# Pool queue: a cap on the indirect DMAs in flight, for the per-chunk gathers and the row scatters

A Trainium2 kernel in raw Bass, reviewed for correctness before it was run.

## The reference

~~~python
import numpy as np
import jax
import jax.numpy as jnp
def _softmax(x, axis=-1):
    return jax.nn.softmax(x, axis=axis)
def _gelu(x):
    return jax.nn.gelu(x, approximate=True)
def _silu(x):
    return jax.nn.silu(x)
def _sigmoid(x):
    return jax.nn.sigmoid(x)
def _layernorm(x, axis=-1, eps=1e-05):
    m = jnp.mean(x, axis=axis, keepdims=True)
    v = jnp.var(x, axis=axis, keepdims=True)
    return (x - m) / jnp.sqrt(v + eps)
def _scatter_add(tgt, idx, src, axis=0):
    return tgt.at[idx].add(src)
def _segment_sum(src, seg, n):
    return jax.ops.segment_sum(src, seg, n)
kernel_name = 'mk_gnn_resnorm_d2_gnn_r8_65776c'
def setup_inputs(seed: int=0):
    np.random.seed(seed)
    _w = jnp.asarray
    def _rec_inputs():
        import jax
        import jax.numpy as jnp
        _gk = jax.random.key(seed)
        x = -0.0003713 + 1 * jax.random.normal(jax.random.fold_in(_gk, 1), (6250, 128), jnp.float32)
        src = jax.random.randint(jax.random.fold_in(_gk, 2), (100000,), 0, 6250, jnp.int32)
        dst = jnp.minimum((6250 * jax.random.uniform(jax.random.fold_in(_gk, 3), (100000,)) ** 2.0).astype(jnp.int32), 49999)
        _o = jnp.argsort(dst, stable=True)
        src = src[_o]
        dst = dst[_o]
        edge_attr_128 = 2.93046e-05 + 1.00006 * jax.random.normal(jax.random.fold_in(_gk, 11), (100000, 128), jnp.float32)
        edge_attr_16 = 0.000268479 + 0.999861 * jax.random.normal(jax.random.fold_in(_gk, 12), (100000, 16), jnp.float32)
        edge_weight = jax.random.uniform(jax.random.fold_in(_gk, 14), (100000,), jnp.float32, 0.0, 9.99999)
        return (x, src, dst, edge_attr_128, edge_attr_16, edge_weight)
    x, src, dst, edge_attr_128, edge_attr_16, edge_weight = _rec_inputs()
    def _L0_gnn_setup():
        import jax, jax.numpy as jnp
        import numpy as np
        N_NODES = 12500
        N_EDGES = 80000
        HIDDEN = 128
        FILTERS = 128
        RADIAL = 50
        CUTOFF = 10.0
        def _linear_params(key, d_in, d_out):
            kw, kb = jax.random.split(key)
            bound = 1.0 / np.sqrt(d_in)
            W = jax.random.uniform(kw, (d_in, d_out), jnp.float32, -bound, bound)
            b = jax.random.uniform(kb, (d_out,), jnp.float32, -bound, bound)
            return (W, b)
        def _gaussian_smearing(d):
            offsets = jnp.linspace(0.0, CUTOFF, RADIAL, dtype=d.dtype)
            coeff = -0.5 / (offsets[1] - offsets[0]) ** 2
            diff = d[:, None] - offsets[None, :]
            return jnp.exp(coeff * diff * diff)
        key = jax.random.key(seed)
        ks = jax.random.split(key, 12)
        x = jax.random.normal(ks[0], (N_NODES, HIDDEN), jnp.float32)
        edge_index = jax.random.randint(ks[1], (2, N_EDGES), 0, N_NODES, jnp.int64 if jax.config.jax_enable_x64 else jnp.int32)
        edge_attr = jax.random.normal(ks[2], (N_EDGES, 16), jnp.float32)
        distances = jax.random.uniform(ks[3], (N_EDGES,), jnp.float32, 0.0, CUTOFF)
        Wm1, bm1 = _linear_params(ks[4], 2 * HIDDEN + RADIAL, FILTERS)
        Wm2, bm2 = _linear_params(ks[5], FILTERS, FILTERS)
        Wm3, bm3 = _linear_params(ks[6], FILTERS, HIDDEN)
        Wu1, bu1 = _linear_params(ks[7], 2 * HIDDEN, HIDDEN)
        Wu2, bu2 = _linear_params(ks[8], HIDDEN, HIDDEN)
        Wi1, bi1 = _linear_params(ks[9], HIDDEN, HIDDEN)
        Wi2, bi2 = _linear_params(ks[10], HIDDEN, HIDDEN)
        return {'x': x, 'edge_index': edge_index, 'edge_attr': edge_attr, 'distances': distances, 'Wm1': Wm1, 'bm1': bm1, 'Wm2': Wm2, 'bm2': bm2, 'Wm3': Wm3, 'bm3': bm3, 'Wu1': Wu1, 'bu1': bu1, 'Wu2': Wu2, 'bu2': bu2, 'Wi1': Wi1, 'bi1': bi1, 'Wi2': Wi2, 'bi2': bi2}
    _L0_gnn_all = _L0_gnn_setup()
    _L0_gnn_in = {k: v for k, v in _L0_gnn_all.items() if k in ('Wm1', 'bm1', 'Wm2', 'bm2', 'Wm3', 'bm3', 'Wu1', 'bu1', 'Wu2', 'bu2', 'Wi1', 'bi1', 'Wi2', 'bi2')}
    del _L0_gnn_all
    def _L1_gnn_setup():
        import jax, jax.numpy as jnp
        import numpy as np
        C = 1.0
        MIN_NORM = 1e-15
        BALL_EPS = 0.004
        def _norm(v):
            return jnp.maximum(jnp.linalg.norm(v, axis=-1, keepdims=True), MIN_NORM)
        def artanh(y):
            return jnp.arctanh(jnp.clip(y, -1.0 + 1e-07, 1.0 - 1e-07))
        def logmap0(p, c):
            sqrt_c = c ** 0.5
            pn = _norm(p)
            return p / (sqrt_c * pn) * artanh(sqrt_c * pn)
        def expmap0(u, c):
            sqrt_c = c ** 0.5
            un = _norm(u)
            return jnp.tanh(sqrt_c * un) * u / (sqrt_c * un)
        def proj(x, c):
            xn = _norm(x)
            maxnorm = (1.0 - BALL_EPS) / c ** 0.5
            return jnp.where(xn > maxnorm, x / xn * maxnorm, x)
        key = jax.random.key(seed)
        k1, k2, k3, k4 = jax.random.split(key, 4)
        N, E, F = (12500, 80000, 128)
        x = 0.01 * jax.random.normal(k1, (N, F), dtype=jnp.float32)
        adj = jax.random.randint(k2, (2, E), 0, N, dtype=jnp.int64)
        edge_attr = jax.random.normal(k3, (E, F), dtype=jnp.float32)
        att_w = jax.random.normal(k4, (1, 3 * F), dtype=jnp.float32) * (1.0 / np.sqrt(3 * F))
        att_b = jnp.zeros((1,), dtype=jnp.float32)
        return {'x': x, 'adj': adj, 'edge_attr': edge_attr, 'att_w': att_w, 'att_b': att_b}
    _L1_gnn_all = _L1_gnn_setup()
    _L1_gnn_in = {k: v for k, v in _L1_gnn_all.items() if k in ('att_w', 'att_b')}
    del _L1_gnn_all
    return {'x': x, 'src': src, 'dst': dst, 'edge_attr_128': edge_attr_128, 'edge_attr_16': edge_attr_16, 'edge_weight': edge_weight, 'L0_gnn_Wm1': _L0_gnn_in['Wm1'], 'L0_gnn_bm1': _L0_gnn_in['bm1'], 'L0_gnn_Wm2': _L0_gnn_in['Wm2'], 'L0_gnn_bm2': _L0_gnn_in['bm2'], 'L0_gnn_Wm3': _L0_gnn_in['Wm3'], 'L0_gnn_bm3': _L0_gnn_in['bm3'], 'L0_gnn_Wu1': _L0_gnn_in['Wu1'], 'L0_gnn_bu1': _L0_gnn_in['bu1'], 'L0_gnn_Wu2': _L0_gnn_in['Wu2'], 'L0_gnn_bu2': _L0_gnn_in['bu2'], 'L0_gnn_Wi1': _L0_gnn_in['Wi1'], 'L0_gnn_bi1': _L0_gnn_in['bi1'], 'L0_gnn_Wi2': _L0_gnn_in['Wi2'], 'L0_gnn_bi2': _L0_gnn_in['bi2'], 'L1_gnn_att_w': _L1_gnn_in['att_w'], 'L1_gnn_att_b': _L1_gnn_in['att_b']}
def reference(x, src, dst, edge_attr_128, edge_attr_16, edge_weight, L0_gnn_Wm1, L0_gnn_bm1, L0_gnn_Wm2, L0_gnn_bm2, L0_gnn_Wm3, L0_gnn_bm3, L0_gnn_Wu1, L0_gnn_bu1, L0_gnn_Wu2, L0_gnn_bu2, L0_gnn_Wi1, L0_gnn_bi1, L0_gnn_Wi2, L0_gnn_bi2, L1_gnn_att_w, L1_gnn_att_b):
    import jax
    import jax.numpy as jnp
    def _L0_gnn_ref(x, edge_index, edge_attr, distances, Wm1, bm1, Wm2, bm2, Wm3, bm3, Wu1, bu1, Wu2, bu2, Wi1, bi1, Wi2, bi2):
        import jax, jax.numpy as jnp
        import numpy as np
        N_NODES = 12500
        N_EDGES = 80000
        HIDDEN = 128
        FILTERS = 128
        RADIAL = 50
        CUTOFF = 10.0
        def _linear_params(key, d_in, d_out):
            kw, kb = jax.random.split(key)
            bound = 1.0 / np.sqrt(d_in)
            W = jax.random.uniform(kw, (d_in, d_out), jnp.float32, -bound, bound)
            b = jax.random.uniform(kb, (d_out,), jnp.float32, -bound, bound)
            return (W, b)
        def _gaussian_smearing(d):
            offsets = jnp.linspace(0.0, CUTOFF, RADIAL, dtype=d.dtype)
            coeff = -0.5 / (offsets[1] - offsets[0]) ** 2
            diff = d[:, None] - offsets[None, :]
            return jnp.exp(coeff * diff * diff)
        silu = jax.nn.silu
        radial = _gaussian_smearing(distances)
        row, col = (edge_index[0], edge_index[1])
        edge_features = jnp.concatenate([x[row], x[col], radial], axis=-1)
        h = silu(edge_features @ Wm1 + bm1)
        h = silu(h @ Wm2 + bm2)
        messages = h @ Wm3 + bm3
        out = jax.ops.segment_sum(messages, col, num_segments=x.shape[0])
        u = silu(jnp.concatenate([x, out], axis=-1) @ Wu1 + bu1)
        u = u @ Wu2 + bu2
        u = silu(u @ Wi1 + bi1)
        return u @ Wi2 + bi2
    def _L1_gnn_ref(x, adj, edge_attr, att_w, att_b):
        import jax, jax.numpy as jnp
        import numpy as np
        C = 1.0
        MIN_NORM = 1e-15
        BALL_EPS = 0.004
        def _norm(v):
            return jnp.maximum(jnp.linalg.norm(v, axis=-1, keepdims=True), MIN_NORM)
        def artanh(y):
            return jnp.arctanh(jnp.clip(y, -1.0 + 1e-07, 1.0 - 1e-07))
        def logmap0(p, c):
            sqrt_c = c ** 0.5
            pn = _norm(p)
            return p / (sqrt_c * pn) * artanh(sqrt_c * pn)
        def expmap0(u, c):
            sqrt_c = c ** 0.5
            un = _norm(u)
            return jnp.tanh(sqrt_c * un) * u / (sqrt_c * un)
        def proj(x, c):
            xn = _norm(x)
            maxnorm = (1.0 - BALL_EPS) / c ** 0.5
            return jnp.where(xn > maxnorm, x / xn * maxnorm, x)
        N = x.shape[0]
        src, dst = (adj[0], adj[1])
        xt = logmap0(x, C)
        xs = xt[src]
        feats = jnp.concatenate([xs, xt[dst], edge_attr], axis=-1)
        adj_att = jax.nn.sigmoid(feats @ att_w.T + att_b)
        ones = jnp.ones((src.shape[0], 1), dtype=xt.dtype)
        agg_add = jax.ops.segment_sum(xs * adj_att, src, num_segments=N)
        cnt_src = jnp.maximum(jax.ops.segment_sum(ones, src, num_segments=N), 1.0)
        cnt_dst = jnp.maximum(jax.ops.segment_sum(ones, dst, num_segments=N), 1.0)
        mean_src = jax.ops.segment_sum(edge_attr, src, num_segments=N) / cnt_src
        mean_dst = jax.ops.segment_sum(edge_attr, dst, num_segments=N) / cnt_dst
        support_t = xt + agg_add + mean_src + mean_dst
        return proj(expmap0(support_t, C), C)
    edge_index = jnp.stack([src, dst])
    x = _layernorm(x + _L0_gnn_ref(x, edge_index, edge_attr_16, edge_weight, L0_gnn_Wm1, L0_gnn_bm1, L0_gnn_Wm2, L0_gnn_bm2, L0_gnn_Wm3, L0_gnn_bm3, L0_gnn_Wu1, L0_gnn_bu1, L0_gnn_Wu2, L0_gnn_bu2, L0_gnn_Wi1, L0_gnn_bi1, L0_gnn_Wi2, L0_gnn_bi2), axis=-1)
    x = _layernorm(x + _L1_gnn_ref(x, edge_index, edge_attr_128, L1_gnn_att_w, L1_gnn_att_b), axis=-1)
    return x
_drawn_inputs = setup_inputs
def setup_inputs(seed=0):
    import zlib
    import numpy as np
    out = dict(_drawn_inputs(seed))
    spreads = {}
    factors = {'edge_attr_128': 8.0,
     'edge_weight': 64.0,
     'L0_gnn_Wm1': 2.855,
     'L0_gnn_bm1': 25.737,
     'L0_gnn_bm2': 5.577,
     'L0_gnn_bu1': 26.791,
     'L0_gnn_bu2': 7.192,
     'L0_gnn_bi1': 4.473,
     'L1_gnn_att_w': 64.0}
    for name, (base, spread) in spreads.items():
        noise = np.random.default_rng([zlib.crc32(name.encode()), seed]).standard_normal(out[name].shape)
        drawn = base * np.exp(spread * noise) if base else spread * noise
        out[name] = jnp.asarray(drawn.astype(out[name].dtype))
    for name, factor in factors.items():
        out[name] = (out[name] * factor).astype(out[name].dtype)
    return out
~~~

## The kernel before

This version passed the check below.

Parts that the change does not touch are left out, as marked.

~~~python
import math
N, E, H = 6250, 100000, 128
P = 128
NB = 49
NP = NB * P
ME = 512
M = 196
LASTB = E - ME
DUP = M * ME - E
TR = 6400
K = 4
RAD = 50
GRP = 4
W = 78
TOP = NP - W
FULL = NB - 1
NE, NGP, NOD = 8, 6, 4
NRD, NVAL, NQW = 6, 3, 4
NWN, NO2, NPR = 4, 4, 2
NCT, NCO, NCP = 7, 6, 3
RC = H + 3
GROUPS = ((62, 6, 504, 408), (51, 5, 404, 324), (39, 4, 296, 232), (27, 3, 188, 148), (17, 2, 104, 80))
NG = len(GROUPS)
FIRST = [sum(q[0] for q in GROUPS[:i]) for i in range(NG)]
LAST = [sum(q[0] for q in GROUPS[:i + 1]) - 1 for i in range(NG)]
CAP = [q[1] * P for q in GROUPS]
FILL = 4
NCST = 264
STAGE = 9400
def edge0(m):
    return min(m * ME, LASTB)
def group_of(m):
    return next(i for i in range(NG) if m <= LAST[i])
def make_units():
    out = []
    for g, (_, k, _, _) in enumerate(GROUPS):
        nb = min(3, 6 // k)
        out += [(g, b, min(nb, NB - b), 0, k) for b in range(0, NB, nb)]
    return out
def make_nodes():
    done = [min(M, math.ceil(math.sqrt(2 * P * (j + 1) / N) * E / ME) + 2) for j in range(NPAIR - 2)] + [M, M]
    tick = []
    for k in done:
        tick.append(max(k + 8, tick[-1] + 5) if tick else k + 8)
    return done, tick
NPAIR = 25
NDONE, NTICK = make_nodes()
PAIRS = [list(range(2 * j, min(2 * j + 2, NB))) for j in range(NPAIR)]
EARLY = 14
BATCH = ((0, 2 * EARLY), (2 * EARLY, NB))
FIRSTB = NTICK[EARLY - 1] + 5
FIRSTB += FIRSTB + EARLY + 7 in NTICK
R0 = M - 6
LASTT = NTICK[-1] + 5
RL = LASTT - R0
RE = RL - 2
FREE, NFREE = 896, 20
C1 = LAST[0] + 1
NEARLY = C1
NQ, NM = P - W, N // (P - W)
NLK = 4
assert NQ * NM == N and NM < P
def limits():
    low = [2 * P * sum(1 for k in NDONE[:-2] if k <= m) for m in range(M)]
    high = [FREE - W if m < NFREE else 2 * EARLY * P - W if m < NEARLY else TOP for m in range(M)]
    return low, high
UNITS = make_units()
NU = len(UNITS)
N0 = sum(1 for q in UNITS if q[0] == 0)
SKIP = 3
def make_ticks():
    ticks = {}
    first = 0
    for g in range(NG):
        n = sum(1 for q in UNITS if q[0] == g) + (SKIP if g == 0 else 0)
        if g < NG - 1:
            a = max(LAST[g] + 7, RL + (BATCH[1][1] - BATCH[1][0] + 1) // 2 + 13)
            d = LAST[g + 1] + 7 - a
            for j in range(n):
                ticks.setdefault(a + j * d // n, []).append(first + j)
        else:
            ticks.setdefault(M + 5, []).extend(range(first, first + n + 2))
        first += n
    return ticks
def unit_at(k):
    u = k if k < N0 else k - SKIP if k >= N0 + SKIP else NU
    return u if u < NU else None
UTICK = make_ticks()
def make_fills():
    out = []
    for g, (_, k, mn, mnl) in enumerate(GROUPS):
        for r in range(mn, k * P, 28):
            out.append((g, 0, FULL, r, min(r + 28, k * P)))
        out.append((g, FULL, NB, mnl, k * P))
    return out
FILLS = make_fills()
USED = {"z0": 2, "zx": 1, "z1": 1, "brow": 48, "cst": 16, "risrc": 64, "ridst": 64, "ld": 224, "c0": 1, "c1": 5,
        "b3": 48, "r0": 12, "rt": 8, "r1": 8, "r2": 12, "xt": 13, "xtc": 13, "r3": 8, "bsr": 1, "relrow": 3, "rd": 64, "rb": 1,
        "rel": 2, "flag": 1, "c2": 5, "wt": 2, "c3": 1, "wready": 1, "pp": 13, "pv": 13, "qp": 13, "qv": 13, "tp": 208, "tq": 208,
        "acc0": 2, "lim": 16}
class Eng:
    def __init__(self, e, met=(), base=()):
        self.e, self.met, self.base = e, dict(met), dict(base)
    def wait_ge(self, sem, value):
        if value > 0:
            value += self.base.get(sem.name, 0)
        if self.met.get(sem.name, 0) < value:
            self.e.wait_ge(sem, value)
            self.met[sem.name] = value
class Region:
    def __init__(self, t, size):
        self.t, self.size, self.off = t, size, 0
    def take(self, shape, dt, words):
        assert self.off + words <= self.size
        v = self.t[:, self.off:self.off + words]
        self.off += words
        if dt is not None:
            v = v.bitcast(dt)
        if len(shape) == 2:
            v = v.rearrange("p (a b) -> p a b", a=shape[0])
        if len(shape) == 3:
            v = v.rearrange("p (a b c) -> p a b c", a=shape[0], b=shape[1])
        return v
PRO = ("z0", "zx", "z1", "brow", "cst", "risrc", "ridst", "ld", "c0", "c1", "b3", "r0", "rt", "r1", "r2", "xt", "xtc",
       "r3", "bsr", "relrow", "rd", "rb", "rel", "flag", "c2", "wt", "c3", "wready", "pp", "pv", "qp", "qv", "tp", "tq",
       "acc0", "lim") + tuple(f"pt{i}" for i in range(6))
LAYER = (tuple(f"rb{i}" for i in range(3)) + tuple(f"qw{i}" for i in range(NQW)) + tuple(f"gp{i}" for i in range(NGP))
         + tuple(f"wb{i}" for i in range(4))
         + ("rsq", "rad", "oh", "od", "otd", "cnt", "h1p", "h1", "h2p", "h2", "w", "acch", "zacch", "rks", "rk", "rkm", "rkr",
            "rkt", "idx", "idxe", "tot", "totd", "pat", "zf", "ok", "self"))
NODES = ("n0", "nz", "nu", "n1", "nt", "n2", "nr", "n3", "nx", "mvs", "dv", "ac", "chain", "rstd", "xn", "sq", "dots",
         "abt", "abc", "abw")
ROWS = (tuple(f"ea{i}" for i in range(NE)) + tuple(f"sc{i}" for i in range(NE)) + tuple(f"wn{i}" for i in range(NWN))
        + ("odr", "bwp", "dm", "lb", "rp", "acce", "zacc"))
REST = tuple(f"ct{i}" for i in range(NCT)) + ("abb", "coh", "apc", "cpr", "cas", "clg", "csg", "cmm", "cev", "fd", "f0", "f1", "f2", "r",
                                            "f5", "f6", "out")
GENERAL = ("gat", "sc0", "sc1", "sc2", "sc3", "ix", "tz", "wb", "rsq", "rad", "h1p", "h1", "h2p", "h2", "oh", "ohp", "oht", "selp",
           "sel", "rp", "rs", "idx", "ea", "dot", "cnt", "tl", "np", "ht", "z1p", "z1", "u", "ut", "uc", "z2", "r",
           "y", "xy", "hs", "dv", "ac", "chain", "abp", "mkp", "lg", "at", "oha", "smm", "f", "out", "x", "xt", "xtc", "z")
def gnn_kernel(nc, A, out):
    import concourse.bass as bass
    from concourse import mybir
    from contextlib import ExitStack
    f32, bf16, i32 = mybir.dt.float32, mybir.dt.bfloat16, mybir.dt.int32
    ALU, ACT, AX = mybir.AluOpType, mybir.ActivationFunctionType, mybir.AxisListType
    V, S, T, G, SP = nc.vector, nc.scalar, nc.tensor, nc.gpsimd, nc.sync
    COEFF = -0.5 / (10.0 / 49.0) ** 2
    ctx = ExitStack()
    with ctx:
        def sb(name, shape, dt=f32):
            return ctx.enter_context(nc.sbuf_tensor(name, shape, dt))
        def dr(name, shape, dt=f32):
            return nc.dram_tensor(name, shape, dt, kind="Internal").ap()
# ... lines 154 to 160 left out
        s = {n: ctx.enter_context(nc.semaphore(n)) for n in PRO + LAYER + NODES + ROWS + REST}
        g = dict(zip(GENERAL, [s[n] for n in REST] + [s[n] for n in PRO if n in USED and n not in ("ld", "b3", "lim")]))
        banks = [ctx.enter_context(nc.psum_tensor(f"bank{i}", [P, 512], f32)) for i in range(8)]
# ... lines 164 to 225 left out
        ones1 = take(ra, [1])
        assert ra.off <= NB * (H + 2) + FREE + NGP * 4 * H
        ra.off = NB * (H + 2) + FREE + NGP * 4 * H
        relrow, qrow = [take(ra, [2, ME], bf16) for _ in range(2)]
        stp = [take(ring, [4, H]) for _ in range(13)]
# ... lines 231 to 236 left out
        SETS = (("s", "src", 0), ("d", "dst", 1))
        SPANS = ((P, 0), (M - P, P))
        def doubled(t):
            return t[:, 0:DUP // P, M - 1], t[0:DUP % P, DUP // P:DUP // P + 1, M - 1]
        LOADED = ((wm3, A["L0_gnn_Wm3"]),
# ... lines 242 to 252 left out
        LASTROWS = ((0, 96), (96, N - FULL * P))
# ... lines 254 to 299 left out
        LD, RI = 14 * 16, 4 * 16
        PT = 16
# ... lines 302 to 583 left out
        ra.off = NB * (H + 2) + FREE
        gp = [take(ra, [4, H]) for _ in range(NGP)]
        rad = [take(ra, [ME]) for _ in range(4)]
        ohd = [take(ring, [4, W]) for _ in range(NOD)]
# ... lines 588 to 609 left out
        bwin = [take(ring, [W]) for _ in range(NWN)]
        row = [take(ring, [4, RC]) for _ in range(NE)]
        assert ring.off >= STAGE + 13 * 4 * H
        pat = take(ring, [FILL * RC])
        lgs = [take(ring, [4]) for _ in range(2)]
        TICKS = range(-6, LASTT)
        ZBLOCKS = [(b, min(b + 7, NB)) for b in range(FREE // P, NB, 7)]
        ZACC = 16 * len(ZBLOCKS)
# ... lines 618 to 652 left out
        NBATCH = [(c1 - c0 + 1) // 2 for c0, c1 in BATCH]
        TBATCH = (FIRSTB, LASTT)
        def batch_at(t):
            for u in range(2):
                c0, c1 = BATCH[u]
                k = t - TBATCH[u]
                if 0 <= k < NBATCH[u] + 9:
                    return u, c0, c1, k
            return None, None, None, None
        def blocks_of(u, k):
            c0, c1 = BATCH[u]
            return range(c0 + 2 * k, min(c0 + 2 * k + 2, c1)) if 0 <= k < NBATCH[u] else ()
        def batch_act(e, t):
            u, c0, c1, k = batch_at(t)
            if u is None:
                return
            n = NBATCH[u]
            if k == 0:
                rstd_act(e, s, 3 * u, nb[0], c0, c1)
            for b in blocks_of(u, k - 2):
                e.wait_ge(s["rstd"], u + 1)
                S.activation(x_sb[:, b, :], x_sb[:, b, :], ACT.Identity, scale=nb[0][:, b:b + 1],
                             bias=nb[2][:, b:b + 1]).then_inc(s["xn"], 1)
            for b in blocks_of(u, k - 3):
                e.wait_ge(s["xn"], b + 1)
                e.wait_ge(s["sq"], b - 1)
                S.activation(sqj[b % 2], x_sb[:, b, :], ACT.Square, accum_out=nb[1][:, b:b + 1]).then_inc(s["sq"], 1)
            if k == n + 4:
                log_scale_root(e, s, 3 * u + 1, c0, c1)
            if k == n + 5:
                log_scale_logs(e, s, 3 * u + 1, c0, c1)
        def batch_dve(e, c, t):
            u, c0, c1, k = batch_at(t)
            if u is None:
                return
            n = NBATCH[u]
            if k == 0:
                e.wait_ge(s["mvs"], 2 * c1)
                rstd_start(s, nb[0], c0, c1)
            if k == 1:
                rstd_end(e, s, c, 3 * u, nb[0], c0, c1)
                V.scalar_tensor_tensor(out=nb[2][:, c0:c1], in0=mv[:, c0:c1, 0], scalar=-1.0, in1=nb[0][:, c0:c1], op0=ALU.mult,
                                       op1=ALU.mult).then_inc(s["rstd"], 1)
            for b in blocks_of(u, k - 3):
                e.wait_ge(s["xn"], b + 1)
                e.wait_ge(s["abw"], 48 * u)
                for j in range(2):
                    e.wait_ge(s["dots"], 2 * b + j - 1)
                    V.tensor_tensor_reduce(out=dotj[j], in0=x_sb[:, b, :], in1=attw[:, j, :], scale=1.0, scalar=0.0,
                                           op0=ALU.mult, op1=ALU.add, accum_out=ab[j][:, b:b + 1]).then_inc(s["dots"], 1)
            if k == n + 4:
                e.wait_ge(s["sq"], c1)
                log_scale_first(s, c0, c1)
            if k == n + 5:
                log_scale_second(e, s, 3 * u + 1, c0, c1)
            if k == n + 6:
                e.wait_ge(s["dots"], 2 * c1)
                log_scale_last(e, s, c, 3 * u + 1, False, c0, c1)
            if k == n + 7:
                m = c1 - c0
                e.wait_ge(s["abt"], u + 1)
                e.wait_ge(s["abw"], 48 * u)
                c.then(V.tensor_copy(abr[0:m, :], banks[(4, 1)[u]][0:m, 0:P]))
                V.tensor_copy(abq[0:m, :], banks[(4, 1)[u]][0:m, P:2 * P]).then_inc(s["abc"], 1)
        def batch_pe(e, t):
            u, c0, c1, k = batch_at(t)
            if u is not None and k == NBATCH[u] + 7:
                e.wait_ge(s["chain"], (u + 1) * (1 + CHLOG) + u * CHTAB)
                for n, lag in (("nz", 1), ("nt", 2), ("nr", 3), ("nx", 4)):
                    e.wait_ge(s[n], sum(1 for j in range(NPAIR) if NTICK[j] + lag <= t))
                e.wait_ge(s["h1"], M if u else 0)
                for j in range(2):
                    i = T.transpose(banks[(4, 1)[u]][0:c1 - c0, j * P:(j + 1) * P], ab[j][:, c0:c1], ident)
                i.then_inc(s["abt"], 1)
        CHLOG, CHTAB = 17, 1
        def tables_read(e, t):
            e.wait_ge(s["abc"], 1 if t > FIRSTB + NBATCH[0] + 7 else 0)
        def batch_sp(e, t):
            u, c0, c1, k = batch_at(t)
            if u is not None and k == NBATCH[u] + 8:
                e.wait_ge(s["abc"], u + 1)
                if u == 0:
                    SP.dma_start(btab.rearrange("(b f) -> b f", f=P)[c0:c1, :], abq[0:c1 - c0, :]).then_inc(s["abw"], 16)
                SP.dma_start(bval.rearrange("(b f) -> b f", f=P)[c0:c1, :], abq[0:c1 - c0, :]).then_inc(s["abw"], 16)
                SP.dma_start(atab.rearrange("(b f) -> b f", f=P)[c0:c1, :], abr[0:c1 - c0, :]).then_inc(s["abw"], 16)
        lk = {"oht": s["otd"], "prd": s["h1p"], "dot": s["h1"]}
        def look(e, name, i):
            if i >= C1:
                e.wait_ge(lk[name], M + i - C1 + 1)
        def row_load(e, i):
            e0 = edge0(i)
            if i >= NE:
                e.wait_ge(s[f"sc{i % NE}"], 64 * (i // NE))
                e.wait_ge(s["rp"], i - NE + 1)
            SP.dma_start(row[i % NE][:, :, 0:H], A["edge_attr_128"][e0:e0 + ME, :].rearrange(
                "(s p) f -> p s f", p=P)).then_inc(s[f"ea{i % NE}"], 16)
        def window_load(e, i):
            e.wait_ge(s["abw"], 48)
            e.wait_ge(s["dm"], i - NWN + 1)
            SP.dma_start(bwin[i % NWN], btab[bass.ds(window(SP, i), W)].rearrange("(o w) -> o w", o=1).to_broadcast(
                [P, W])).then_inc(s[f"wn{i % NWN}"], 16)
        def rows_loaded(e, i):
            for j in range(NE):
                if i >= j:
                    e.wait_ge(s[f"ea{j}"], 16 * ((i - j) // NE + 1))
        def windows_loaded(e, i):
            for j in range(NWN):
                e.wait_ge(s[f"wn{j}"], 16 * ((i - j) // NWN + 1))
        def slots_done(e, i):
            for j in range(NE):
                if i >= j:
                    e.wait_ge(s[f"sc{j}"], 64 * ((i - j) // NE + 1))
        def rows_sp(e, r):
            if 0 <= r + 3 < M:
                row_load(e, r + 3)
            if 0 <= r + 3 < C1:
                window_load(e, r + 3)
        def rows_pool(e, i):
            e.wait_ge(s["idx"], i + 1)
            e.wait_ge(s["idxe"], 4)
            e.wait_ge(s["zf"], 16 * len(FILLS))
            e.wait_ge(s["lb"], i + 1)
            for n in range(4):
                G.indirect_dma_start(
                    out=gtab[group_of(i)][:, :], out_offset=bass.IndirectOffsetOnAxis(ap=idx[:, n, i:i + 1], axis=0),
                    in_=row[i % NE][:, n, :], in_offset=None).then_inc(s[f"sc{i % NE}"], 16)
        def rows_act(e, i):
            if 0 <= i < M:
                e.wait_ge(s[f"ea{i % NE}"], 16 * (i // NE + 1))
                S.copy(row[i % NE][:, :, RC - 1:RC], lo["s"][:, :, i:i + 1])
                e.wait_ge(s["dm"], i + 1)
                if i < C1:
                    for n in range(4):
                        k = S.activation(prod[i % NPR][:, n, :], prod[i % NPR][:, n, :], ACT.Identity,
                                         accum_out=row[i % NE][:, n, H:H + 1])
                    k.then_inc(s["lb"], 1)
                else:
                    for n in range(4):
                        k = S.activation(prl[i % NPR][:, n, :], prl[i % NPR][:, n, :], ACT.Identity, accum_out=lgs[i % 2][:, n:n + 1])
                    k.then_inc(lk["dot"], 1)
                    look(e, "dot", i)
                    S.activation(row[i % NE][:, :, H:H + 1], lgs[i % 2].rearrange("p (s o) -> p s o", o=1), ACT.Sigmoid,
                                 bias=attb[:, :]).then_inc(s["lb"], 1)
        def row_bank(i):
            return small_bank(R0 + i + 1) if i < RL - 1 else banks[(3, 7, 4)[i % 3]]
        def rows_read(e, r):
            i = r - 2 if r - 2 < RL - 1 else r - 3
            if 0 <= i < M and not (i == RL - 2 and r == RL + 1):
                if i < RL - 1:
                    small_done(e, R0 + r)
                e.wait_ge(s["rp"], i + 1)
                if i >= NFREE:
                    e.wait_ge(s["zacc"], ZACC)
                e.wait_ge(s["zacch"], 1)
                e.wait_ge(s["acce"], i)
                v = acce[:, bass.ds(window(V, i), W)]
                V.tensor_tensor(v, v, row_bank(i)[:, 256:256 + W], ALU.add).then_inc(s["acce"], 1)
        def rows_dve(e, r):
            i = r
            if 0 <= i < M:
                v = prod[i % NPR] if i < C1 else prl[i % NPR]
                e.wait_ge(s["lb"], i - NPR + 1)
                e.wait_ge(s["rp"], i - NO2 + 1)
                V.tensor_tensor(od2[i % NO2], iotap[:, 0:W].rearrange("p (o b) -> p o b", o=1).to_broadcast([P, 4, W]),
                                rel[:, :, i:i + 1].to_broadcast([P, 4, W]), ALU.is_equal).then_inc(s["odr"], 1)
                e.wait_ge(s[f"ea{i % NE}"], 16 * (i // NE + 1))
                V.tensor_tensor(v[:, :, 0:H], row[i % NE][:, :, 0:H], attp.rearrange("p (o f) -> p o f", o=1).to_broadcast(
                    [P, 4, H]), ALU.mult)
                if i >= C1:
                    bk = banks[(1, 2)[i % 2]][:, :].rearrange("p (s m) -> p s m", s=4)
                    look(e, "prd", i)
                    for n in range(4):
                        V.scalar_tensor_tensor(out=v[:, n, H:H + NM], in0=iota[:, 0:NM], scalar=srcm[:, n, i:i + 1], in1=bk[:, n, 0:NM],
                                               op0=ALU.is_equal, op1=ALU.mult)
                    V.tensor_copy(v[:, :, H + NM:H + NM + 1], bk[:, :, NM:NM + 1]).then_inc(s["dm"], 1)
                    return
                e.wait_ge(s[f"wn{i % NWN}"], 16 * (i // NWN + 1))
                e.wait_ge(s["dm"], i)
                V.tensor_copy(bwinp, bwin[i % NWN]).then_inc(s["bwp"], 1)
                e.wait_ge(s["odr"], i + 1)
                e.wait_ge(s["bwp"], i + 1)
                V.tensor_tensor(v[:, :, H:H + W], od2[i % NO2], bwinp.rearrange("p (o b) -> p o b", o=1).to_broadcast([P, 4, W]),
                                ALU.mult).then_inc(s["dm"], 1)
        def rows_pe(e, r, first):
            i = r - 1
            if 0 <= i < M:
                bk = row_bank(i)
                if i < RL - 1:
                    small_free(e, R0 + r)
                else:
                    e.wait_ge(s["acce"], max(i - 2, RL - 1))
                e.wait_ge(s["odr"], i + 1)
                e.wait_ge(s[f"ea{i % NE}"], 16 * (i // NE + 1))
                for n in range(4):
                    k = T.matmul(bk[:, 256:256 + W], row[i % NE][:, n, 0:H], od2[i % NO2][:, n, :], start=(first and n == 0),
                                 stop=(n == 3), skip_group_check=True)
                k.then_inc(s["rp"], 1)
        def layer_sp(e):
            settled(e)
            for k in range(NQW):
                SP.dma_start(qw[k][W:P, :], A["L0_gnn_Wm1"][256:256 + RAD, :]).then_inc(s[f"qw{k}"], 16)
            for t in TICKS:
                for i in duo_at(t, 1):
                    e.wait_ge(s["h1p"], i - NRD + 1)
                    e.wait_ge(s["rsq"], i - 3)
                    dist_load(e, i)
                i = chunk(t, 0)
                if i is not None:
                    e.wait_ge(s["otd"], i - 2)
                    SP.dma_start(rb[i % 3][0:W].rearrange("p s e -> p (s e)"), reld[i:i + 1, :].to_broadcast([W, ME])).then_inc(
                        s[f"rb{i % 3}"], 16)
                i = chunk(t, 0)
                if i is not None:
                    e.wait_ge(s["h1p"], i - NQW + 1)
                    SP.dma_start(qw[i % NQW][0:W], qtab[bass.ds(window(SP, i), W), :]).then_inc(s[f"qw{i % NQW}"], 16)
                if 8 <= t < 8 + 2 * len(FILLS) and t % 2 == 0:
                    q, b0, b1, r0, r1 = FILLS[(t - 8) // 2]
                    e.wait_ge(s["pat"], 1)
                    SP.dma_start(
                        gtab[q][0:NB * CAP[q], :].rearrange("(b r) f -> b (r f)", r=CAP[q])[b0:b1, r0 * RC:r1 * RC].rearrange(
                            "b (r f) -> b r f", f=FILL * RC),
                        pat[0:b1 - b0, :].rearrange("p (o f) -> p o f", o=1).to_broadcast(
                            [b1 - b0, (r1 - r0) // FILL, FILL * RC])).then_inc(s["zf"], 16)
                if t == M + 4:
                    e.wait_ge(s["h1p"], M)
                    for b0, b1 in ZBLOCKS:
                        SP.dma_start(acce[:, b0 * P:b1 * P].rearrange("p (b f) -> p b f", f=H), zerof[:, 0:H].rearrange(
                            "p (o f) -> p o f", o=1).to_broadcast([P, b1 - b0, H])).then_inc(s["zacc"], 16)
                batch_sp(e, t)
                rows_sp(e, t - R0)
        def layer_pool(e):
            e.wait_ge(s["tp"], 13 * 16)
            e.wait_ge(s["r2"], 3)
            e.wait_ge(s["b3"], 48)
            e.wait_ge(s["rb"], 1)
            e.wait_ge(s["c1"], 5)
            e.wait_ge(s["r3"], 5)
            for t in TICKS:
                i = chunk(t, 0)
                if i is not None:
                    e.wait_ge(s["h1p"], i + 1 - NGP)
                    for n in range(4):
                        G.indirect_dma_start(
                            out=gp[i % NGP][:, n, :], out_offset=None, in_=ptab[:, :],
                            in_offset=bass.IndirectOffsetOnAxis(ap=gis[:, n, i:i + 1], axis=0)).then_inc(s[f"gp{i % NGP}"], 16)
            for i in range(RE):
                rows_pool(e, i)
        def layer_act(e):
            settled(e)
            for t in TICKS:
                i = chunk(t, 5)
                if i is not None:
                    e.wait_ge(s["h2p"], i + 1)
                    e.wait_ge(s["w"], i - NVAL + 1)
                    S.activation(val[i % NVAL].rearrange("p s f -> p (s f)"), banks[(2, 6)[i % 2]][:, :], ACT.Silu).then_inc(
                        s["h2"], 1)
                for i in duo_at(t, 0):
                    v = rad[i % NRD][64:128, :]
                    e.wait_ge(s[f"wb{i % 4}"], 16 * (i // 4 + 1))
                    S.activation(v, v, ACT.Square, bias=noffu[64:128]).then_inc(s["rsq"], 1)
                for i in duo_at(t, -1):
                    v = rad[i % NRD][64:128, :]
                    e.wait_ge(s["rsq"], i + 1)
                    radial_exp(v, v).then_inc(s["rad"], 1)
                if 0 <= t < 7:
                    S.copy(acch[:, 7 * t * H:7 * (t + 1) * H].rearrange("p (b f) -> p b f", f=H), zerof.rearrange(
                        "p (o f) -> p o f", o=1).to_broadcast([P, 7, H]))
                if t == 6:
                    S.copy(acce[:, 0:FREE].rearrange("p (b f) -> p b f", f=H), zerof.rearrange(
                        "p (o f) -> p o f", o=1).to_broadcast([P, FREE // P, H])).then_inc(s["zacch"], 1)
                i = chunk(t, 3)
                if i is not None:
                    e.wait_ge(s["h1p"], i + 1)
                    e.wait_ge(s["h2p"], i - 1)
                    S.activation(h1[i % 2], banks[(1, 5)[i % 2]][:, :], ACT.Silu, bias=bcol[:, 3:4]).then_inc(s["h1"], 1)
                j, bl, n = pair_at(t, 3)
                if j is not None:
                    e.wait_ge(s["n2"], j + 1)
                    e.wait_ge(s["n3"], j)
                    S.activation(nr[:, 0:n, :], banks[4][:, 0:n * P].rearrange("p (u f) -> p u f", u=n), ACT.Silu,
                                 bias=b21[:, :]).then_inc(s["nr"], 1)
                j, bl, n = pair_at(t, 1)
                if j is not None:
                    e.wait_ge(s["nz"], j + 1)
                    e.wait_ge(s["n1"], j)
                    S.activation(nu[:, 0:n, :], nz[:, 0:n, :], ACT.Silu).then_inc(s["nu"], 1)
                batch_act(e, t)
                rows_act(e, t - R0)
        def ranks_ready(e):
            tmp = idx[:, 0, :].bitcast(f32)
            e.wait_ge(s["r2"], 12)
            V.memset(pos0[:, 0, :], 0.0).then_inc(s["rks"], 1)
            for n in range(1, 4):
                V.tensor_tensor(pos0[:, n, :], hi["s"][:, 0, :], hi["s"][:, n, :], ALU.is_equal).then_inc(s["rks"], 1)
            for j, (n, u) in enumerate(((2, 1), (3, 1), (3, 2))):
                e.wait_ge(s["rks"], 4 + 2 * j)
                V.tensor_tensor(tmp, hi["s"][:, u, :], hi["s"][:, n, :], ALU.is_equal).then_inc(s["rks"], 1)
                e.wait_ge(s["rks"], 5 + 2 * j)
                V.tensor_tensor(pos0[:, n, :], pos0[:, n, :], tmp, ALU.add).then_inc(s["rks"], 1)
            e.wait_ge(s["rks"], 10)
            for q in range(NG):
                v = pos0[:, :, FIRST[q]:LAST[q] + 1]
                V.scalar_tensor_tensor(out=v, in0=hi["s"][:, :, FIRST[q]:LAST[q] + 1], scalar=float(CAP[q]), in1=v, op0=ALU.mult,
                                       op1=ALU.add).then_inc(s["rks"], 1)
        def tiles_ready(e):
            e.wait_ge(s["tp"], 13 * 16)
            e.wait_ge(s["flag"], 1)
            e.wait_ge(s["pv"], 13)
            V.tensor_copy(iotap, iota).then_inc(s["acc0"], 1)
            V.tensor_copy(attp, attw[:, 2, :]).then_inc(s["acc0"], 1)
            V.memset(acc[:, 1, :], 0.0)
            V.memset(pat, 0.0).then_inc(s["self"], 1)
            for n in range(4):
                V.tensor_scalar(drow[:, n:n + 1], pcol, float(n * P + NB * CAP[NG - 1]), None, ALU.add)
                V.tensor_scalar(drow0[:, n:n + 1], pcol, float(n * P + NB * CAP[0]), None, ALU.add)
            V.memset(rtot, 0.0)
            for v in ohs:
                k = V.memset(v, 0.0)
            k.then_inc(s["idxe"], 1)
            e.wait_ge(s["idxe"], 1)
            V.scalar_tensor_tensor(out=dearly, in0=iota[:, 0:RE].rearrange("p (o i) -> p o i", o=1).to_broadcast([P, 4, RE]),
                                   scalar=float(ME), in1=drow0.rearrange("p (s o) -> p s o", o=1).to_broadcast([P, 4, RE]),
                                   op0=ALU.mult, op1=ALU.add).then_inc(s["idxe"], 1)
            e.wait_ge(s["rks"], 10 + NG)
            for v, d in zip(doubled(pos0), (drow[:, 0:DUP // P], drow[0:DUP % P, DUP // P:DUP // P + 1])):
                V.tensor_copy(v, d).then_inc(s["rks"], 1)
            e.wait_ge(s["self"], 1)
            for n in range(FILL):
                k = V.memset(pat[:, (n + 1) * RC - 1:(n + 1) * RC], -1.0)
            k.then_inc(s["pat"], 1)
            e.wait_ge(s["rks"], 12 + NG)
            e.wait_ge(s["acc0"], 2)
        def layer_dve(e):
            c = Chain(e, s["chain"])
            settled(e)
            for r in row:
                V.memset(r[:, :, H + 1:H + 2], 1.0)
            for t in TICKS:
                rows_read(e, t - R0)
                i = chunk(t, 8)
                if i is not None:
                    e.wait_ge(s["zacch"], 1)
                    e.wait_ge(s["acch"], i)
                    small_done(e, t)
                    v = acch[:, bass.ds(window(V, i), W)]
                    V.tensor_tensor(v, v, small_bank(t - 1)[:, 0:W], ALU.add).then_inc(s["acch"], 1)
                i = chunk(t, 2)
                if i is not None:
                    small_done(e, t)
                    e.wait_ge(s["tot"], i)
                    e.wait_ge(s["totd"], group_of(i))
                    V.tensor_tensor(rlocp, rtot, small_bank(t - 1)[:, 128:128 + NB], ALU.add).then_inc(s["rkt"], 1)
                    V.tensor_tensor(rtot, rtot, small_bank(t - 1)[:, 192:192 + NB], ALU.add).then_inc(s["tot"], 1)
                    e.wait_ge(s["cnt"], i)
                    e.wait_ge(s["nz"], sum(1 for q in NTICK if q + 1 < t))
                    V.tensor_tensor(acc[:, 1, :], acc[:, 1, :], small_bank(t - 1)[:, 344:344 + NB], ALU.add).then_inc(s["cnt"], 1)
                i = chunk(t, 0)
                if i is not None:
# ... lines 1011 to 1100 left out
        def layer_pe(e):
            settled(e)
            for t in TICKS:
# ... lines 1104 to 1141 left out
                if i is not None:
                    v, bk = gp[i % NGP], banks[(1, 5)[i % 2]]
                    e.wait_ge(s["h1"], i - 1)
                    e.wait_ge(s[f"gp{i % NGP}"], 64 * (i // NGP + 1))
                    for n in range(4):
                        T.matmul(bk[:, n * P:(n + 1) * P], v[:, n, :], ident, start=(n == 0), stop=False, is_transpose=True,
# ... lines 1148 to 1210 left out
        RTICKS = range(RL, M + 6)
        PARTS = ((0, 24), (24, NB))
        OWN = (6, 8, 9, 11)
# ... lines 1214 to 1218 left out
        TAB = RL + NBATCH[1] + 9
# ... lines 1220 to 1474 left out
        ZEROS = [(i, j) for i in range(K) for j in range(5)]
# ... lines 1476 to 1478 left out
        SCAT = [("h", "d", m) for m in range(M)] + [(k, k, m) for m in range(M) for k in "sd"]
        HOTS = [(k, m) for _, k, m in SCAT] + [(k, m) for m in range(M) for k in "ds"]
        NS, NH = len(SCAT), len(HOTS)
# ... lines 1482 to 1493 left out
        LOADS = [("h", b) for b in range(NB)] + [(k, b) for b in range(NB) for k in "sd"]
        def general_sp(e):
# ... lines 1496 to 1513 left out
            for n in range(4):
                e.wait_ge(g[f"sc{n}"], 16 * NS)
            for j, (k, b) in enumerate(LOADS):
                e.wait_ge(g["np"], j)
# ... lines 1518 to 1524 left out
        def general_pool(e):
# ... lines 1526 to 1529 left out
            for m in range(M):
# ... lines 1531 to 1536 left out
                while j < NS and (j <= m or m == M - 1):
                    e.wait_ge(g["rs"], j + 1)
                    e.wait_ge(g["idx"], 2 * j + 2)
                    for n in range(4):
                        e.wait_ge(g[f"sc{n}"], 16 * j)
                        G.indirect_dma_start(
                            out=tabs[SCAT[j][0]][n][:, :],
                            out_offset=bass.IndirectOffsetOnAxis(ap=gidx[:, n:n + 1], axis=0),
                            in_=grs[:, n, :], in_offset=None, compute_op=ALU.add).then_inc(g[f"sc{n}"], 16)
                    j += 1
        def general_act(e):
# ... lines 1548 to 1551 left out
            def scatter(j):
# ... lines 1553 to 1556 left out
                for n in range(4):
                    e.wait_ge(g[f"sc{n}"], 16 * j)
                S.copy(grs[:, :, :].rearrange("p s f -> p (s f)"), banks[5][:, :]).then_inc(g["rs"], 1)
            for b in range(NB):
# ... lines 1561 to 1595 left out
        def general_dve(e):
# ... lines 1597 to 1619 left out
            def scatter(j):
# ... lines 1621 to 1625 left out
                for n in range(4):
                    e.wait_ge(g[f"sc{n}"], 16 * j)
                V.tensor_scalar(gidx[:, :], gidf[:, :], dummy, None, ALU.add).then_inc(g["idx"], 1)
            for j in range(M):
# ... lines 1630 to 1836 left out
_INS = ['x', 'src', 'dst', 'edge_attr_128', 'edge_weight', 'L0_gnn_Wm1', 'L0_gnn_bm1', 'L0_gnn_Wm2', 'L0_gnn_bm2',
# ... lines 1838 to 1858 left out
def kernel(**inputs):
# ... lines 1860 to 1865 left out
    for name in _INS + ["consts"]:
        a = consts() if name == "consts" else _np.ascontiguousarray(inputs[name])
        arrays[f"in_{name}"] = a
        args[name] = nc.dram_tensor(f"in_{name}", a.shape, _mybir.dt.from_np(a.dtype), kind="ExternalInput").ap()
    out = nc.dram_tensor("out_0", (6250, 128), _mybir.dt.float32, kind="ExternalOutput").ap()
# ... lines 1871 to 1874 left out
~~~

## The change

The change bounds how many indirect DMAs the Pool queue has outstanding. A new constant `INFLIGHT = 4` and a helper `landed` make Pool wait, before it issues indirect DMA number k, until number k - 4 has landed. The helper derives slot, round and position from the running DMA number and uses the existing `gp` and `sc` semaphores, so no new semaphore is needed. Both the `ptab` gathers in `layer_pool` and the `gtab` scatters in `rows_pool` go through it.

~~~diff
--- before.py
+++ after.py
@@ -25,8 +25,9 @@
 LAST = [sum(q[0] for q in GROUPS[:i + 1]) - 1 for i in range(NG)]
 CAP = [q[1] * P for q in GROUPS]
 FILL = 4
 NCST = 264
+INFLIGHT = 4
 STAGE = 9400
 def edge0(m):
     return min(m * ME, LASTB)
 def group_of(m):
@@ -766,14 +767,19 @@
             if 0 <= r + 3 < M:
                 row_load(e, r + 3)
             if 0 <= r + 3 < C1:
                 window_load(e, r + 3)
+        def landed(e, name, ring, k):
+            if k >= 0:
+                i = k // 4
+                e.wait_ge(s[f"{name}{i % ring}"], 64 * (i // ring) + 16 * (k % 4 + 1))
         def rows_pool(e, i):
             e.wait_ge(s["idx"], i + 1)
             e.wait_ge(s["idxe"], 4)
             e.wait_ge(s["zf"], 16 * len(FILLS))
             e.wait_ge(s["lb"], i + 1)
             for n in range(4):
+                landed(e, "sc", NE, 4 * i + n - INFLIGHT)
                 G.indirect_dma_start(
                     out=gtab[group_of(i)][:, :], out_offset=bass.IndirectOffsetOnAxis(ap=idx[:, n, i:i + 1], axis=0),
                     in_=row[i % NE][:, n, :], in_offset=None).then_inc(s[f"sc{i % NE}"], 16)
         def rows_act(e, i):
@@ -891,8 +897,9 @@
                 i = chunk(t, 0)
                 if i is not None:
                     e.wait_ge(s["h1p"], i + 1 - NGP)
                     for n in range(4):
+                        landed(e, "gp", NGP, 4 * i + n - INFLIGHT)
                         G.indirect_dma_start(
                             out=gp[i % NGP][:, n, :], out_offset=None, in_=ptab[:, :],
                             in_offset=bass.IndirectOffsetOnAxis(ap=gis[:, n, i:i + 1], axis=0)).then_inc(s[f"gp{i % NGP}"], 16)
             for i in range(RE):
~~~

## The check

The check is the build for the chip, then a run in the instruction-level simulator with its race detector on. The run must end, and the outputs must be finite and agree with the reference within bounds. The ways it can end:

A. it passes
B. a data race: two accesses to the same memory (SBUF, PSUM or DRAM) that nothing orders, a PSUM bank conflict among them
C. a semaphore race: a wait that different increments can meet, or an increment or clear that is not ordered with a wait and can change what the wait sees
D. deadlock or hang: instructions wait on each other for ever, whether the build finds the cycle, the simulator stops, or the run times out
E. NaN or inf turns up in an output or on the way
F. wrong values: finite, but they differ from the reference by more than the check allows
G. a read of memory that was never written or still holds another tile's data, or an access out of bounds
H. the build refuses the kernel: no space, an operand or instruction that the hardware rules do not allow, or a check of the builder such as low-precision accumulation
I. the chip stops the program with an error

## The review, before the run

**What the new wait asks.** With `INFLIGHT = 4`, `4 * i + n - INFLIGHT` is `4 * (i - 1) + n`. So before DMA n of chunk i, Pool waits for DMA n of chunk i - 1. The threshold is `64 * (i // ring) + 16 * (k % 4 + 1)`, with i here being the previous chunk. Within a round the thresholds are 16, 32, 48 and 64.

**Who increments those semaphores.** The four gathers of a chunk all carry `.then_inc(s[f"gp{i % NGP}"], 16)`. The four scatters of a chunk all carry `.then_inc(s[f"sc{i % NE}"], 16)`. The four share one semaphore, and none waits for another of the same chunk.

Worked case, gathers, i = 1, n = 0: k = 0, so the wait is `gp0 >= 16`. Chunk 0's DMAs 0 to 3 have no wait among them, because `landed` returns at once for k < 0. All four can be in flight, each adding 16 to `gp0`. The value 16 can come from DMA 0, from DMA 1, or from partial increments of several. The thresholds 32 and 48 are equally ambiguous; only 64 names a definite set.

The Trainium skill's DMA page says that two in-flight DMAs sharing a semaphore can let such a wait pass before the intended one lands. It also says that queue order does not order completion. This is a wait that different increments can meet, and chunk 1 of the gathers meets it first, well before any scatter.

**How the surrounding code avoids this.** Visible DMA waits take the whole sum or have one DMA outstanding per semaphore. PE waits `64 * (i // NGP + 1)` on `gp`. `row_load` waits `64 * (i // NE)` on `sc`. The general path gives each n its own `sc{n}`. The `dist_load` guard on `rsq` keeps an older `wb` load from overlapping the next. The new helper is the first visible wait for part of a group.

**Rounds.** At i = 7, n = 0 the wait is `gp0 >= 80`. Chunk 0's 64 are complete by then: chunk 6 was issued after `h1p >= 1`, and PE's chunk 0 waited for 64. For `sc`, reloading a row slot waits for the previous round's 64, and the chain through `ea` and `lb` reaches Pool. The ambiguity lies only among the four DMAs of one chunk.

**Deadlock.** Each new wait names a DMA that Pool issued earlier, and nothing later is needed for it to finish. The threshold never exceeds what has been issued. The `met` cache only drops waits already satisfied. No cycle is added.

**Data.** Consumers still wait for full counts, so `gp` tiles, row slots and tables keep their old ordering. The new wait is only a throttle. An early pass changes how many DMAs are outstanding, not which bytes are read, so wrong values, NaN and stale reads are not expected.

**Shapes, space, operands.** No tile, dtype, access pattern or semaphore is added. The extra Pool waits are ordinary. `landed` is defined in the scope of both callers.

**Least trust.** `landed(e, "gp", NGP, 4 * i + n - INFLIGHT)` at n = 0, 1 and 2, and the same call on `sc`. The only escape is a detector that treats DMAs on one Pool queue as completing in issue order. No visible line relies on that. Waiting on the previous chunk's full 64, or one semaphore per n, would remove the doubt.

Chances: A 0.28, B 0.03, C 0.62, D 0.03, E 0.00, F 0.01, G 0.01, H 0.01, I 0.01.

Forecast: C

## The result

The version failed with a semaphore race.

~~~text
SemaphoreRace: Pool (I-9573) waits for semaphore $149 gp0 >= 16, which can be met by Pool (I-9561) (incremented it to 16) and also by Pool (I-9570) (incremented it to 64): on hardware the wait may pass after either.
~~~

## The repair

A later version passed the same check. Against the failing version:

~~~diff
--- before.py
+++ after.py
@@ -13,26 +13,25 @@
 GRP = 4
 W = 78
 TOP = NP - W
 FULL = NB - 1
 NE, NGP, NOD = 8, 6, 4
 NRD, NVAL, NQW = 6, 3, 4
 NWN, NO2, NPR = 4, 4, 2
 NCT, NCO, NCP = 7, 6, 3
 RC = H + 3
-GROUPS = ((62, 6, 504, 408), (51, 5, 404, 324), (39, 4, 296, 232), (27, 3, 188, 148), (17, 2, 104, 80))
+GROUPS = ((62, 6, 504, 408), (47, 5, 368, 296), (36, 4, 268, 212), (26, 3, 180, 140), (18, 2, 112, 84), (7, 1, 24, 16))
 NG = len(GROUPS)
 FIRST = [sum(q[0] for q in GROUPS[:i]) for i in range(NG)]
 LAST = [sum(q[0] for q in GROUPS[:i + 1]) - 1 for i in range(NG)]
 CAP = [q[1] * P for q in GROUPS]
 FILL = 4
 NCST = 264
-INFLIGHT = 4
 STAGE = 9400
 def edge0(m):
     return min(m * ME, LASTB)
 def group_of(m):
     return next(i for i in range(NG) if m <= LAST[i])
 def make_units():
     out = []
     for g, (_, k, _, _) in enumerate(GROUPS):
         nb = min(3, 6 // k)
@@ -762,29 +761,24 @@
         def slots_done(e, i):
             for j in range(NE):
                 if i >= j:
                     e.wait_ge(s[f"sc{j}"], 64 * ((i - j) // NE + 1))
         def rows_sp(e, r):
             if 0 <= r + 3 < M:
                 row_load(e, r + 3)
             if 0 <= r + 3 < C1:
                 window_load(e, r + 3)
-        def landed(e, name, ring, k):
-            if k >= 0:
-                i = k // 4
-                e.wait_ge(s[f"{name}{i % ring}"], 64 * (i // ring) + 16 * (k % 4 + 1))
         def rows_pool(e, i):
             e.wait_ge(s["idx"], i + 1)
             e.wait_ge(s["idxe"], 4)
             e.wait_ge(s["zf"], 16 * len(FILLS))
             e.wait_ge(s["lb"], i + 1)
             for n in range(4):
-                landed(e, "sc", NE, 4 * i + n - INFLIGHT)
                 G.indirect_dma_start(
                     out=gtab[group_of(i)][:, :], out_offset=bass.IndirectOffsetOnAxis(ap=idx[:, n, i:i + 1], axis=0),
                     in_=row[i % NE][:, n, :], in_offset=None).then_inc(s[f"sc{i % NE}"], 16)
         def rows_act(e, i):
             if 0 <= i < M:
                 e.wait_ge(s[f"ea{i % NE}"], 16 * (i // NE + 1))
                 S.copy(row[i % NE][:, :, RC - 1:RC], lo["s"][:, :, i:i + 1])
                 e.wait_ge(s["dm"], i + 1)
                 if i < C1:
@@ -880,31 +874,37 @@
                         pat[0:b1 - b0, :].rearrange("p (o f) -> p o f", o=1).to_broadcast(
                             [b1 - b0, (r1 - r0) // FILL, FILL * RC])).then_inc(s["zf"], 16)
                 if t == M + 4:
                     e.wait_ge(s["h1p"], M)
                     for b0, b1 in ZBLOCKS:
                         SP.dma_start(acce[:, b0 * P:b1 * P].rearrange("p (b f) -> p b f", f=H), zerof[:, 0:H].rearrange(
                             "p (o f) -> p o f", o=1).to_broadcast([P, b1 - b0, H])).then_inc(s["zacc"], 16)
                 batch_sp(e, t)
                 rows_sp(e, t - R0)
+        def buffer_free(e, i, n):
+            j = i - NGP
+            if j >= 0:
+                e.wait_ge(s["h1p"], j + 1)
+                if n > 0 and j >= 3:
+                    name, v = (("w", j - 2), ("rk", j + 4), ("h2p", j))[n - 1]
+                    e.wait_ge(s[name], v)
         def layer_pool(e):
             e.wait_ge(s["tp"], 13 * 16)
             e.wait_ge(s["r2"], 3)
             e.wait_ge(s["b3"], 48)
             e.wait_ge(s["rb"], 1)
             e.wait_ge(s["c1"], 5)
             e.wait_ge(s["r3"], 5)
             for t in TICKS:
                 i = chunk(t, 0)
                 if i is not None:
-                    e.wait_ge(s["h1p"], i + 1 - NGP)
                     for n in range(4):
-                        landed(e, "gp", NGP, 4 * i + n - INFLIGHT)
+                        buffer_free(e, i, n)
                         G.indirect_dma_start(
                             out=gp[i % NGP][:, n, :], out_offset=None, in_=ptab[:, :],
                             in_offset=bass.IndirectOffsetOnAxis(ap=gis[:, n, i:i + 1], axis=0)).then_inc(s[f"gp{i % NGP}"], 16)
             for i in range(RE):
                 rows_pool(e, i)
         def layer_act(e):
             settled(e)
             for t in TICKS:
                 i = chunk(t, 5)
~~~

## Which parts matter

Each of these was run through the same check:

- only the part of the repair at lines 22 to 22 (from `GROUPS = ((62, 6, 504, 408), (51, 5, 404, 324), (39, 4, 296, 232), (27`) of the failing version: failed with a semaphore race, as before
- only the part of the repair at lines 781 to 781 (from `landed(e, "sc", NE, 4 * i + n - INFLIGHT)`) of the failing version: failed with a semaphore race, as before
- only the part of the repair at lines 889 to 889 (from `def layer_pool(e):`) of the failing version: failed with a semaphore race, as before
- the repair without its part at lines 22 to 22 (from `GROUPS = ((62, 6, 504, 408), (51, 5, 404, 324), (39, 4, 296, 232), (27`) of the failing version: passed the check
- the repair without its part at lines 29 to 29 (from `INFLIGHT = 4`) of the failing version: passed the check
- the repair without its part at lines 771 to 774 (from `def landed(e, name, ring, k):`) of the failing version: passed the check

## Why

**The fault.** In `layer_pool` the four gathers of one chunk are issued in a row, and each ends in `.then_inc(s[f"gp{i % NGP}"], 16)`. They share one semaphore, and for chunk 0 no wait stands between them, because `landed` does nothing while k is negative. The helper then asks for part of that sum: `64 * (i // ring) + 16 * (k % 4 + 1)`.

**The arithmetic.** At chunk 1, n = 0, `4 * i + n - INFLIGHT` is 0, so `landed` waits for `gp0 >= 16`. No other trip of `layer_pool` asks for that threshold on that semaphore, so this is the reported wait. Chunk 0's four increments carry `gp0` through 16, 32, 48 and 64. The tool names Pool I-9561, which took it to 16, and Pool I-9570, which took it to 64. Those are the first and last of chunk 0's four increments, by the counts in the message.

The gathers are unordered among themselves, so the one that came last could have come first. The wait means "gather 0 has landed", but the count only says that some 16 increments have arrived. The waits for 32 and 48 are ambiguous in the same way. Only 64 names a definite set.

**What the repair does.** It deletes the call `landed(e, "gp", NGP, 4 * i + n - INFLIGHT)` and the call on `sc`. The gather path gets `buffer_free` instead, which waits on `h1p`, `w`, `rk` and `h2p` and never on part of a `gp` sum. This is a cure: the ambiguous waits are gone, and PE's wait for `64 * (i // NGP + 1)` remains. It is not the same throttle, since `buffer_free` does not count landed DMAs.

**What the runs decide.**
- Removing only the `sc` call (line 781) still fails. The gather call remains there, and the failing version's message names `gp0`.
- The part at line 889 is only the inserted `buffer_free`, which nothing calls on its own. Its failure says nothing about `sc`.
- The new `GROUPS` alone fails, and the repair without it passes, so it has nothing to do with the fault.
- Keeping `INFLIGHT = 4`, or keeping the definition of `landed`, still passes. Without a call they are dead code.

Neither `buffer_free` nor its counts are needed for the cure. The version before the change has neither `landed` call and only the plain `h1p` wait, and it passed.

**Ways to keep a cap (not run).** Pool could wait for the previous chunk's full 64, or each n could have its own semaphore.

**Not settled.** No run shown keeps the `sc` call with the `gp` call gone. The scatter code has the same shape, so it should race as well, but that is inference. No run takes out the replacement in the gather loop by itself.

## On a chip

The wait would be unreliable on a chip too: the Trainium skill's page "DMA: Bandwidth & Descriptors" says increments of DMAs in flight on one semaphore can fill a count before the intended DMA has landed. By the code the harm is a loose cap: 64 is the first threshold that proves chunk 0 landed, so up to seven gathers could be in flight instead of four. Wrong data is not indicated, because PE still waits for the full 64 and the earlier version passed without these waits.

## The review in hindsight

The review was right. The deciding step was the worked case "i = 1, n = 0: k = 0, so the wait is `gp0 >= 16`", joined with the observation that chunk 0's four gathers have no wait among them. That is the exact semaphore and threshold in the tool message.

It also kept the kind of fault apart from data damage: it noted that consumers wait for full counts, so the early pass weakens a throttle and does not expose stale bytes.

The review put the `sc` call on the same footing as the `gp` call. The code supports that by analogy, but no run shown tests `sc` alone. The remaining 0.28 for a pass rested on a detector that might treat one Pool queue as completing in order; the message shows it does not.

## What to carry to other kernels

When several DMAs in flight add to one semaphore, only the full sum names which of them have landed. With four DMAs in flight together, a wait for 16, 32 or 48 out of 64 is ambiguous even if all were issued from one queue in order. Check this in any change that adds a throttle or a finer wait on an existing DMA semaphore: list every increment that can be outstanding at the wait, and ask whether a different subset reaches the threshold. A wait that only paces issue is checked as strictly as one that protects data.
